# Output-projection scheduling in the last attention window: merged eight-pair tiles for two middle chunks, split tiles for the outer chunks, and the hand-over into the second FFN stream

A Trainium2 kernel in raw Bass for eight cores, reviewed for correctness before it was run.

## The reference

~~~python
import numpy as np
import jax
import jax.numpy as jnp
def _softmax(x, axis=-1):
    return jax.nn.softmax(x, axis=axis)
def _gelu(x):
    return jax.nn.gelu(x, approximate=True)
def _silu(x):
    return jax.nn.silu(x)
def _sigmoid(x):
    return jax.nn.sigmoid(x)
def _layernorm(x, axis=-1, eps=1e-5):
    m = jnp.mean(x, axis=axis, keepdims=True)
    v = jnp.var(x, axis=axis, keepdims=True)
    return (x - m) / jnp.sqrt(v + eps)
def _scatter_add(tgt, idx, src, axis=0):
    return tgt.at[idx].add(src)
def _segment_sum(src, seg, n):
    return jax.ops.segment_sum(src, seg, n)
kernel_name = 'mk_macaron_d1_jaxref_1024_a3c2a1'
def setup_inputs(seed: int = 0):
    np.random.seed(seed)
    _w = jnp.asarray
    def _L0_attn_setup():
        import jax, jax.numpy as jnp
        import numpy as np
        import math
        N_HEADS, D_HEAD, D_MODEL = (16, 64, 1024)
        B, S = (4, 2048)
        NEG_MASK = -100000.0
        key = jax.random.key(seed)
        ks = jax.random.split(key, 9)
        bound = math.sqrt(6.0 / (D_MODEL + D_HEAD))
        def w(k):
            return jax.random.uniform(k, (N_HEADS, D_MODEL, D_HEAD), jnp.float32, -bound, bound)
        return {'x': jax.random.normal(ks[0], (B, S, D_MODEL), jnp.float32), 'Q_w': w(ks[1]), 'Q_b': jnp.zeros((N_HEADS, D_HEAD), jnp.float32), 'K_w': w(ks[2]), 'K_b': jnp.zeros((N_HEADS, D_HEAD), jnp.float32), 'V_w': w(ks[3]), 'V_b': jnp.zeros((N_HEADS, D_HEAD), jnp.float32), 'O_w': jax.random.uniform(ks[4], (N_HEADS, D_HEAD, D_MODEL), jnp.float32, -bound, bound), 'O_b': jnp.zeros((D_MODEL,), jnp.float32)}
    _L0_attn_in = _L0_attn_setup()
    def _L0_ffn_setup():
        import jax, jax.numpy as jnp
        import numpy as np
        D_MODEL, D_FF, RANK = (1024, 4096, 256)
        B, S = (4, 4096)
        key = jax.random.key(seed)
        ks = jax.random.split(key, 7)
        return {'x': jax.random.normal(ks[0], (B, S, D_MODEL), dtype=jnp.float32), 'U1': jax.random.normal(ks[1], (D_MODEL, RANK), dtype=jnp.float32) * 0.02, 'V1': jax.random.normal(ks[2], (RANK, D_FF), dtype=jnp.float32) * 0.02, 'b1': jnp.zeros((D_FF,), dtype=jnp.float32), 'U2': jax.random.normal(ks[3], (D_FF, RANK), dtype=jnp.float32) * 0.02, 'V2': jax.random.normal(ks[4], (RANK, D_MODEL), dtype=jnp.float32) * 0.02, 'b2': jnp.zeros((D_MODEL,), dtype=jnp.float32)}
    _L0_ffn_in = _L0_ffn_setup()
    _d = {
        "L0_attn_x": _L0_attn_in["x"],
        "L0_attn_Q_w": _L0_attn_in["Q_w"],
        "L0_attn_Q_b": _L0_attn_in["Q_b"],
        "L0_attn_K_w": _L0_attn_in["K_w"],
        "L0_attn_K_b": _L0_attn_in["K_b"],
        "L0_attn_V_w": _L0_attn_in["V_w"],
        "L0_attn_V_b": _L0_attn_in["V_b"],
        "L0_attn_O_w": _L0_attn_in["O_w"],
        "L0_attn_O_b": _L0_attn_in["O_b"],
        "L0_ffn_U1": _L0_ffn_in["U1"],
        "L0_ffn_V1": _L0_ffn_in["V1"],
        "L0_ffn_b1": _L0_ffn_in["b1"],
        "L0_ffn_U2": _L0_ffn_in["U2"],
        "L0_ffn_V2": _L0_ffn_in["V2"],
        "L0_ffn_b2": _L0_ffn_in["b2"],
    }
    _x0 = _d["L0_attn_x"]
    _d["L0_attn_x"] = jax.random.normal(jax.random.fold_in(jax.random.key(seed), 1), (8, 2048, 1024), dtype=_x0.dtype)
    del _x0
    return _d
def reference(L0_attn_x, L0_attn_Q_w, L0_attn_Q_b, L0_attn_K_w, L0_attn_K_b, L0_attn_V_w, L0_attn_V_b, L0_attn_O_w, L0_attn_O_b, L0_ffn_U1, L0_ffn_V1, L0_ffn_b1, L0_ffn_U2, L0_ffn_V2, L0_ffn_b2):
    def _L0_attn_ref(x, Q_w, Q_b, K_w, K_b, V_w, V_b, O_w, O_b):
        import jax, jax.numpy as jnp
        import numpy as np
        import math
        N_HEADS, D_HEAD, D_MODEL = (16, 64, 1024)
        B, S = (4, 2048)
        NEG_MASK = -100000.0
        q = jnp.einsum('bpm,hmd->bphd', x, Q_w) + Q_b
        k = jnp.einsum('bpm,hmd->bphd', x, K_w) + K_b
        v = jnp.einsum('bpm,hmd->bphd', x, V_w) + V_b
        logits = jnp.einsum('bqhd,bkhd->bhqk', q, k) / math.sqrt(D_HEAD)
        s = logits.shape[-1]
        causal = jnp.triu(jnp.ones((s, s), dtype=bool), k=1)
        logits = jnp.where(causal, NEG_MASK, logits)
        scores = jax.nn.softmax(logits, axis=-1)
        attn = jnp.einsum('bhqk,bkhd->bqhd', scores, v)
        return jnp.einsum('bqhd,hdm->bqm', attn, O_w) + O_b
    def _L0_ffn_ref(x, U1, V1, b1, U2, V2, b2):
        import jax, jax.numpy as jnp
        import numpy as np
        D_MODEL, D_FF, RANK = (1024, 4096, 256)
        B, S = (4, 4096)
        P = jnp.einsum('bsd,dr->bsr', x, U1)
        H = jax.nn.gelu(jnp.einsum('bsr,rf->bsf', P, V1) + b1)
        Q = jnp.einsum('bsf,fr->bsr', H, U2)
        return jnp.einsum('bsr,rd->bsd', Q, V2) + b2
    x = L0_attn_x
    x = x + 0.5 * _L0_ffn_ref(_layernorm(x, axis=-1), L0_ffn_U1, L0_ffn_V1, L0_ffn_b1, L0_ffn_U2, L0_ffn_V2, L0_ffn_b2)
    x = x + _L0_attn_ref(_layernorm(x, axis=-1), L0_attn_Q_w, L0_attn_Q_b, L0_attn_K_w, L0_attn_K_b, L0_attn_V_w, L0_attn_V_b, L0_attn_O_w, L0_attn_O_b)
    x = x + 0.5 * _L0_ffn_ref(_layernorm(x, axis=-1), L0_ffn_U1, L0_ffn_V1, L0_ffn_b1, L0_ffn_U2, L0_ffn_V2, L0_ffn_b2)
    return x
~~~

## The kernel before

This version passed the check below.

Parts that the change does not touch are left out, as marked.

~~~python
import collections
import itertools
import numpy as np
import ml_dtypes
import concourse.bass as bass
import concourse.mybir as mybir
from concourse.bass_utils import run_bass_kernel_spmd
F32 = mybir.dt.float32
BF16 = mybir.dt.bfloat16
AF = mybir.ActivationFunctionType
OP = mybir.AluOpType
AX = mybir.AxisListType
S = 2048
D = 1024
NM = D // 128
NP = 8
RK = 256
DF = 4096
NF = DF // 128
TC = 512
NCH = S // TC
EPS = 1e-5
KB = 1024
C_B1, C_B2, C_QB, C_KB, C_OB, NCOL = 0, 32, 40, 48, 56, 64
class Queue:
    def __init__(self, nc, name):
        self.sem = nc.alloc_semaphore("q_" + name)
# ... lines 28 to 54 left out
class Landing:
    def __init__(self, nc, name):
        self.sem = nc.alloc_semaphore("d_" + name)
# ... lines 58 to 62 left out
def build_nc(debug=()):
    nc = bass.Bass("TRN2", target_bir_lowering=False, dynamic_dma_scratch_size=2048)
    def dram(name, shape, dt=F32, kind="ExternalInput"):
        return nc.dram_tensor(name, shape, dt, kind=kind).ap()
# ... lines 67 to 87 left out
    PE, ACT, DVE, POOL, SP = (Queue(nc, n) for n in ("pe", "act", "dve", "pool", "sp"))
    pos = [2176]
    def region(size):
        o = pos[0]
        pos[0] += size
        assert pos[0] <= 229344, pos[0]
        return o
    def at(name, shape, dt, off):
        return nc.alloc_sbuf_tensor_at(name, [128] + shape, dt, offset=off)
    R_X, R_YB, R_AT = region(64 * KB), region(32 * KB), region(32 * KB)
    R_V, R_QK, R_PT, R_W = region(24 * KB), region(24 * KB), region(8 * KB), region(16 * KB)
    R_SQ, R_RS, R_VAR = region(8 * KB), region(4 * KB), region(4 * KB)
    R_C = region(5 * KB)
    x = at("x", [NCH, NM, TC], F32, R_X)
    yb = at("yb", [NCH, NM, TC], BF16, R_YB)
    attn = at("attn", [NCH, NP, TC], BF16, R_AT)
    sq = at("sq", [NM, TC], BF16, R_SQ)
    rstd = at("rstd", [2, TC], F32, R_RS)
# ... lines 106 to 127 left out
    ps = nc.alloc_psum_tensor("ps", [128, 8, 512], F32)
    bank_free = {b: None for b in range(8)}
    ld_cb, ld_cf, ld_of, ld_cols, ld_vb = (Landing(nc, n) for n in ("cb", "cf", "of", "cols", "vb"))
    t_cb = ld_cb.load(SP, cbf[:, :, :], d_cb)
    ld_x = [[Landing(nc, f"x{c}{i}") for i in range(4)] for c in range(NCH)]
    t_x = [[None] * 4 for _ in range(NCH)]
    def load_x(c, i):
        t_x[c][i] = ld_x[c][i].load(SP, x[:, c, 2 * i:2 * i + 2, :], d_x[c, :, 2 * i:2 * i + 2, :])
# ... lines 136 to 139 left out
    def ln_square(q, i, src, ready, free, buf):
        o, a = buf[:, 2 * i:2 * i + 2, :], src[:, 2 * i:2 * i + 2, :]
        q.need(ready, free)
        if q is ACT:
            return q.do(lambda e: e.activation(o, a, AF.Square))
        return q.do(lambda e: e.tensor_tensor(o, a, a, OP.mult))
# ... lines 146 to 193 left out
    def ffn_v1(F, g):
# ... lines 195 to 198 left out
        PE.run(lambda e: e.matmul(ps[:, b, :], F["v1"][:, fc // 4, 0, 128 * (fc % 4):128 * (fc % 4 + 1)],
                                  F["pb"][:, c % 2, 0, :], start=True, stop=False))
        t = PE.do(lambda e: e.matmul(ps[:, b, :], F["v1"][:, fc // 4, 1, 128 * (fc % 4):128 * (fc % 4 + 1)],
                                     F["pb"][:, c % 2, 1, :], start=False, stop=True))
        if fc == NF - 1:
            F["pb_free"][c % 2] = t
# ... lines 205 to 228 left out
    def ffn_v2(F, c, m, b):
        PE.need(F["t_qm"][c], F["t_v2"], bank_free[b])
        PE.run(lambda e: e.matmul(ps[:, b, :], F["v2"][:, 0, 128 * m:128 * (m + 1)], F["qm"][:, c % 2, 0, :],
                                  start=True, stop=False))
        t = PE.do(lambda e: e.matmul(ps[:, b, :], F["v2"][:, 1, 128 * m:128 * (m + 1)], F["qm"][:, c % 2, 1, :],
                                     start=False, stop=True))
        if m == NM - 1:
            F["qm_free"][c % 2] = t
# ... lines 237 to 241 left out
    def new_ffn(**kw):
        F = dict(t_pb={}, t_gelu={}, t_u2={}, t_qm={}, pb_free=[None, None], qm_free=[None, None],
# ... lines 244 to 250 left out
    NST = 6
# ... lines 252 to 262 left out
    st_n = [0]
    def stage(src):
        i = st_n[0] % NST
        st_n[0] += 1
        SP.need(st_free[i])
        return i, ld_st[i].load(SP, stg[:, i, :], src)
    u1_st = [stage(d_u1[i].rearrange("p c r -> p (c r)")) for i in range(2)]
    for i in range(4):
        load_x(0, i)
# ... lines 272 to 275 left out
    def load_v1u2(j):
        w_in["v1", j] = stage(d_v1[j].rearrange("p a f -> p (a f)"))
        w_in["u2", j] = stage(d_u2[j].rearrange("p c r -> p (c r)"))
    def cast_v1u2(j):
        i, t = w_in["v1", j]
# ... lines 281 to 287 left out
    def load_v2():
        for r in range(2):
            w_in["v2", r] = stage(d_v2[r])
    def center_v2():
        F1["t_v2"], F1["t_v2r"] = [], []
# ... lines 293 to 307 left out
    def center_b2():
        DVE.need(t_b2h)
        t = DVE.do(lambda e: e.tensor_reduce(small[:, 37:38], b2h, AX.X, OP.add))
        PE.need(t, t_of, bank_free[6])
        t = PE.do(lambda e: e.matmul(ps[:, 6, 0:1], onef[:, :], small[:, 37:38], start=True, stop=True))
        DVE.need(t)
        t = DVE.do(lambda e: e.tensor_copy(mb2, ps[:, 6, 0:1]))
# ... lines 315 to 366 left out
    t_mu = {}
    ld_mu = [Landing(nc, f"mu{i}") for i in range(NCH)]
    def keep_mean(c, b, tok):
        DVE.need(tok, st_free[5] if c >= 2 else None)
        t_mu[c] = DVE.do(lambda e: e.tensor_copy(mu[c], ps[:, b, :]))
        bank_free[b] = [bank_free[b], t_mu[c]]
    L = {"sqf": sq_free, ("c", 0): cast0}
# ... lines 374 to 383 left out
    t_b2h = DVE.do(lambda e: e.tensor_scalar(b2h, cols[:, C_B2:C_B2 + 8], 0.5, None, OP.mult))
    t_yb = [None] * NCH
    sq1 = at("sq1", [NM, TC], BF16, R_W + 8 * KB)
    def ln1_prep(c, i):
# ... lines 388 to 400 left out
    def mean_out(c, b):
        PE.need(F1["t_qm"][c], F1["t_v2"], bank_free[b])
        PE.run(lambda e: e.matmul(ps[:, b, :], rmb[:, 0, :], qm[:, c % 2, 0, :], start=True, stop=False))
        t = PE.do(lambda e: e.matmul(ps[:, b, :], rmb[:, 1, :], qm[:, c % 2, 1, :], start=False, stop=True))
        F1["qm_free"][c % 2] = t
        DVE.need(t, F1["t_b2"], [F1["t_xin"][c, m] for m in range(NM)])
# ... lines 407 to 411 left out
    def ln2_tile(c, m, b):
        t = ffn_v2(F1, c, m, b)
        if m % 2:
            def square():
                L.setdefault(("s2", c), []).append(ln_square(ACT, m // 2, x[:, c], t, L["sqf"], sq))
            if c == NCH - 1:
                soon(1500, square)
            else:
# ... lines 420 to 432 left out
    def f1_break(c, banks):
        lo = 0 if c + 1 < NCH else 1
        hi = 2 if c >= 1 else 1
        t = ln_rstd(lo, hi, [L.get(("v", c + 1)), L.get(("v2", c - 1))])
        if c >= 1:
            L["r2", c - 1] = t
        if c + 1 < NCH:
            tk = u1_chunk(F1, c + 1, banks, yb[:, c + 1], None)
            L["u1", c + 1] = tk
# ... lines 442 to 455 left out
    for i in range(4):
        put(0, 18 + i, load_x, 2, i)
        put(1, 5 + i, load_x, 3, i)
    for i, s in enumerate((18, 20, 23, 26)):
        put(0, s, ln1_prep, 1, i)
    put(0, 28, ln1_stat, 1, 5, 6)
# ... lines 462 to 464 left out
    for m in range(NM):
        put(0, 4 + 3 * m, x_center, 0, m)
        for c in range(1, NCH):
            put(c, (0, 1, 2, 5, 8, 11, 20, 21)[m] if c > 1 else (4, 7, 10, 13, 16, 19, 20, 21)[m], x_center, c, m)
    for c in range(1, NCH):
        for m in range(8):
            put(c, (3 if c > 1 else 5) + (3 * m) // 2, ln2_tile, c - 1, m, (7, 5, 6)[m % 3])
        put(c, 15 if c > 1 else 17, mean_out, c - 1, 6)
        put(c, 17 if c > 1 else 18, ln2_stat, c - 1, 7)
        if c + 1 < NCH:
            for i in range(4):
                put(c, 14 + i, ln1_prep, c + 1, i)
# ... lines 477 to 480 left out
    def stream(F, chunks, head=()):
        n = chunks * NF
        for g in range(n + 2):
# ... lines 484 to 487 left out
            if g >= 2:
# ... lines 489 to 491 left out
                if u % NF:
                    ffn_u2(F, u)
        assert not extra, extra.keys()
    ld_sc = [Landing(nc, f"sc{i}") for i in range(4)]
    t_sc = []
# ... lines 497 to 501 left out
    V = [at(f"V{i}", [16, 2, 192], BF16, R_V + 12 * KB * i) for i in range(2)]
    QZ = [at(f"QZ{i}", [2, S], BF16, R_QK + 12 * KB * i) for i in range(2)]
    KM = [at(f"KM{i}", [S], BF16, R_QK + 12 * KB * i + 8 * KB) for i in range(2)]
# ... lines 505 to 510 left out
    LR = [at("LR0", [TC], F32, R_RS + 2 * KB), at("LR1", [TC], F32, R_VAR + 2 * KB)]
# ... lines 512 to 529 left out
    def run_due(upto=None):
        t = now[0] if upto is None else upto
        for a in [a for a in agenda if a[0] <= t]:
            agenda.remove(a)
            a[1]()
    def main_bank():
        ab_n[0] += 1
        return 6 + ab_n[0] % 2
    def side_bank():
        return 6 + (ab_n[0] + 1) % 2
    def w_load(i, src, free=None):
# ... lines 541 to 546 left out
    def qk_proj(p, which, ch, q=DVE, b=None):
        s = (p + 1) % 2
        b = main_bank() if b is None else b
        PE.need(t_w["qk"[which], p], t_yb[ch], bank_free[b])
        t = None
        for k in range(NM):
# ... lines 553 to 557 left out
            else:
                t = PE.do(f)
        if ch == NCH - 1:
            wq_free[which] = t
        if p == 0:
# ... lines 563 to 568 left out
        q.need(t, qk_free[s], t_cols)
        if p == 0 and which == 1:
            q.need(L["mud", 0 if ch < 2 else 1])
        toks = []
        if which == 0:
            for h in range(2):
                r = slice(64 * h, 64 * h + 64)
                toks.append(DVE.do(lambda e, r=r, h=h: e.tensor_scalar(
                    QZ[s][r, h, csl], ps[r, b, :], cols[r, C_QB + p:C_QB + p + 1], None, OP.add)))
        elif q is ACT:
            toks.append(ACT.do(lambda e: e.activation(
                KM[s][:, csl], ps[:, b, :], AF.Identity, bias=cols[:, C_KB + p:C_KB + p + 1])))
# ... lines 581 to 586 left out
        def squares():
            DVE.need(toks, nfree[n] if p or nfree[n] else st_free[3])
            if which == 0:
                for h in range(2):
# ... lines 591 to 601 left out
    def norm(p, which, ch, b=None):
        n, tn = L["n", p, which, ch]
        nsq, nfree = (nsq_b, nsqb_free) if p == 0 else (nsq_a, nsq_free)
        b = side_bank() if b is None else b
        PE.need(tn, bank_free[b])
        t = PE.do(lambda e: e.matmul(ps[:, b, :], blk2, nsq[:, n, :], start=True, stop=True))
        nfree[n] = t
        DVE.need(t)
# ... lines 610 to 628 left out
    def bound_out(p):
        b = side_bank()
        PE.need(L["u", p], bank_free[b], t_cf)
        for h in range(2):
            f = lambda e, h=h: e.matmul(ps[:, b, h:h + 1], sel[:, h, :], ucol[:, 3:4], start=True, stop=True)
            if h == 0:
                PE.run(f)
# ... lines 636 to 662 left out
    def bound0_out(cs):
        b, n = side_bank(), len(cs)
        v = uc0[:, cs[0]:cs[-1] + 1]
        PE.need(L["u0", cs[0]], bank_free[b], t_cf)
        for h in range(2):
            f = lambda e, h=h: e.matmul(ps[:, b, n * h:n * h + n], sel[:, h, :], v, start=True, stop=True)
            if h == 0:
                PE.run(f)
# ... lines 671 to 681 left out
    def v_proj(gr, kt0, b=None):
        b = main_bank() if b is None else b
        PE.need(t_w["v", gr], t_yb[kt0 // 4], bank_free[b])
        for kt in (kt0, kt0 + 1):
# ... lines 686 to 708 left out
    def norm_mid(p, main, which):
        u = 0
        for _ in main:
            yield 1
            u += 1
            if u == 4:
                for w, ch in which:
                    yield from norm(p, w, ch)
    def go(gen):
        for _ in gen:
            pass
# ... lines 720 to 734 left out
    def v_ones(i, k=None):
        POOL.need(st_free, L.get(("v1f", i)))
        v = V[i] if k is None else V[i][:, 4 * k:4 * k + 4]
        t_one.append(POOL.do(lambda e: e.memset(v[:, :, :, 64:128], 1.0)))
    def q_zeros(i):
# ... lines 740 to 774 left out
    put(2, 22, first_stage)
    put(2, 18, lambda: go(qk_proj(0, 0, 0, b=5)))
    put(2, 25, lambda: go(qk_proj(0, 1, 0, b=7)))
    put(2, 27, lambda: go(norm(0, 0, 0, 5)))
    put(2, 28, lambda: go(norm(0, 1, 0, 6)))
    put(2, 29, lambda: go(v_proj(0, 0, 7)))
    put(2, 31, lambda: go(v_proj(0, 2, 5)))
    put(3, 16, lambda: go(qk_proj(0, 0, 1, b=5)))
    put(3, 19, lambda: go(qk_proj(0, 1, 1, b=6)))
    put(3, 21, lambda: go(norm(0, 0, 1, 7)))
    put(3, 23, lambda: go(v_proj(0, 4, 5)))
    put(3, 24, lambda: go(norm(0, 1, 1, 6)))
    put(3, 27, bound0, (0, 1))
    put(3, 31, bound0_root, (0, 1))
    vslot_free = [t_one, t_one]
    stream(F1, NCH)
    POOL.need(F1["t_u2"][127], F1["t_gelu"][127])
    q_zeros(0)
    for b in range(3):
        bank_free[b] = [F1["t_gelu"][g] for g in range(125, 128) if g % 3 == b]
    def bridge():
        yield from v_proj(0, 6)
        for m in range(NM):
            if m == 1:
                yield from bound0_out((0, 1))
            ln2_tile(3, m, main_bank())
            yield 1
            yield 1
        mean_out(3, main_bank())
        L["v1f", 1] = [F1["qm_free"][1], L["mud", 2], L["mud", 3]]
        qk_free[0] = [t_z[2:], F1["qm_free"][1]]
        yield 1
        yield 1
        yield from qk_proj(0, 0, 2)
        if len(L["s2", 3]) < 4:
            run_due(1e12)
        b = main_bank()
        L["sqf"] = t = ln_sum(b, sq, L["s2", 3])
        def root():
# ... lines 814 to 821 left out
        soon(400, root)
        yield from qk_proj(0, 1, 2, ACT)
        yield from norm_mid(0, v_proj(0, 8), [(0, 2)])
        yield from norm_mid(0, v_proj(0, 10), [(1, 2)])
        bound0((2,))
        soon(1500, lambda: bound0_root((2,)))
        while t_yb[3] is None:
            run_due(agenda[0][0])
        yield from qk_proj(0, 0, 3)
        wqk_cast(1, 0)
        if ("u0", 2) not in L:
            run_due(1e12)
        yield from bound0_out((2,))
        yield from qk_proj(0, 1, 3, ACT)
        wqk_cast(1, 1)
        yield from norm_mid(0, v_proj(0, 12), [(0, 3)])
        yield from norm_mid(0, v_proj(0, 14), [(1, 3)])
        bound0((3,))
        soon(1500, lambda: bound0_root((3,)))
# ... lines 841 to 844 left out
    ORDER = [(0, 0), (1, 0), (0, 1), (1, 1), (2, 0), (2, 1), (3, 0), (3, 1)]
    ORDER7 = [(0, 0), (0, 1), (1, 0), (1, 1), (2, 0), (2, 1), (3, 0), (3, 1)]
    steps = []
    for p in range(NP):
        for it, (c, h) in enumerate(ORDER7 if p == NP - 1 else ORDER):
            n = 2 * c + 2
            for r in range(n):
# ... lines 852 to 856 left out
    LAG = 3
    def tile_cols(c, kt):
        return max(0, 128 * (kt - 4 * c))
    def qk_step(i):
# ... lines 861 to 870 left out
        for j in range(2):
            kt = 2 * r + j
            f = lambda e, j=j, kt=kt: e.matmul(
                ps[:, 2 * sl + j, lo:TC], KM[s][:, 128 * kt:128 * (kt + 1)],
                QZ[s][:, h, TC * c + lo:TC * (c + 1)], start=True, stop=True)
            if j == 0:
                PE.run(f)
# ... lines 878 to 889 left out
        if r >= n - 2:
# ... lines 891 to 893 left out
            L["pt", i] = POOL.do(lambda e, v=v: e.tensor_tensor(v, v, mask, OP.mult))
        if r == n - 1 and (i + 1 == len(steps) or steps[i + 1][0] != p):
            L["qkend", p] = t_e[i]
            qk_free[s] = t
    def av_step(i):
# ... lines 899 to 905 left out
        for j in range(2):
            kt = 2 * r + j
            lo = tile_cols(c, kt)
            f = lambda e, kt=kt, lo=lo, j=j: e.matmul(
                ps[:, b, lo:TC], V[gr % 2][:, kt, pr, 64 * h:64 * h + 128], pt[:, i % 4, j, lo:TC],
                start=(kt == 0), stop=(kt == 4 * c + 3), skip_group_check=True)
            if j == 0:
                PE.run(f)
# ... lines 914 to 921 left out
        ACT.need(t, LR_free[q])
        t_ln = ACT.do(lambda e: e.activation(LR[q][vr, :], ps[dr, b, :], AF.Ln))
        tn = []
        def invert():
            ACT.need(t_ln)
            tn.append(ACT.do(lambda e: e.activation(LR[q][vr, :], LR[q][vr, :], AF.Exp, scale=-1.0)))
        def multiply():
            DVE.need(tn, t_sc)
            td = DVE.do(lambda e: e.tensor_tensor(attn[vr, c, p, :], ps[vr, b, :], LR[q][vr, :], OP.mult))
            bank_free[b] = td
            LR_free[q] = td
            t_at[p, c, h] = td
        if i + 1 < len(steps) and steps[i + 1][4] == 2:
            invert()
            later.setdefault(i + LAG + 1, []).append(multiply)
        else:
            later.setdefault(i + LAG + 1, []).append(invert)
            later.setdefault(i + LAG + 2, []).append(multiply)
        if i + 1 == len(steps) or steps[i + 1][0] != p:
            if p % 2:
                vslot_free[gr % 2] = [t]
    def bound0_last():
        if ("u0", 3) not in L:
            run_due(1e12)
        yield from bound0_out((3,))
    def window(p):
        gr = p // 2 + 1
        new = p % 2 == 0 and gr < 4
        more = p + 2 < NP
        mains = [(lambda w=w, ch=ch: qk_proj(p + 1, w, ch)) for w in range(2) for ch in range(4)]
        if gr < 4:
            mains += [(lambda kt=kt: v_proj(gr, kt)) for kt in range(8 * (p % 2), 8 * (p % 2) + 8, 2)]
        if p == NP - 2:
            mains += [(lambda: o_most(*o_left.popleft())) for _ in range(3)]
        after = {}
        if new:
            def new_v():
                vb_load(gr)
                for j in range(2):
                    wv_load(gr, j)
            after[-1] = new_v
            after[3] = lambda: [wv_cast(gr, j) for j in range(2)]
        if more:
            after[4] = lambda: wqk_load(p + 2, 0)
            after[6] = lambda: wqk_cast(p + 2, 0)
            after[8] = lambda: wqk_load(p + 2, 1)
            after[10] = lambda: wqk_cast(p + 2, 1)
        if p == 0:
            yield from bridge()
        if -1 in after:
            after[-1]()
        pend, square_at, bank_at, root_at = list(range(8)), {}, 0.0, None
        def one_norm(n):
            nonlocal root_at, bank_at
            if ("n", p + 1, n // 4, n % 4) not in L:
                run_due(1e12)
            yield from norm(p + 1, n // 4, n % 4)
            bank_at = now[0] + 1300
            if n == 7:
                bound(p + 1)
                root_at = now[0] + 2700
        def small(n, u):
            nonlocal root_at
            if pend and now[0] >= max(bank_at, square_at.get(pend[0], 1e12)) and (u <= 5 or n >= 9):
                yield from one_norm(pend.pop(0))
            elif root_at is not None and ("u", p + 1) not in L and now[0] >= root_at:
                bound_root(p + 1)
                root_at += 1700
            elif root_at is not None and ("u", p + 1) in L and now[0] >= max(root_at, bank_at) and u <= 5:
                root_at = None
                yield from bound_out(p + 1)
        for n, mk in enumerate(mains):
            u = 0
            for _ in mk():
                yield 1
                u += 1
                if p == 0 and n == 0 and u == 7:
                    yield from bound0_last()
                elif u < 8:
                    yield from small(n, u)
            bank_at = now[0] + (2300 if n < 4 else 1500)
            if n < 8:
                square_at[n] = now[0] + (3800 if n < 4 else 2900)
            if n in after:
                after[n]()
        while pend:
            yield from one_norm(pend.pop(0))
        if ("b", p + 1) in L and ("u", p + 1) not in L:
            bound_root(p + 1)
        if p + 1 not in t_nb:
            yield from bound_out(p + 1)
        if gr < 4 and p % 2:
            L["vbuse", gr] = t_V[gr, 15]
    wo = at("wo", [NM, NP, 128], BF16, R_W)
    wos = at("wos", [3, NP, 128], F32, R_V)
    xb3 = [at("xb3a", [NM, TC], BF16, R_QK + 12 * KB), at("xb3b", [NM, TC], BF16, R_V)]
    u1c = at("u1c", [NM, RK], BF16, R_QK + 20 * KB)
    pb2 = at("pb2", [2, 2, TC], BF16, R_V + 8 * KB)
    v1c = at("v1c", [8, 2, 512], BF16, R_YB)
    u2c = at("u2c", [NF, RK], BF16, R_YB + 16 * KB)
    v2c = at("v2c", [2, D], BF16, R_V + 12 * KB)
    qm2 = at("qm2", [2, 2, TC], BF16, R_V + 16 * KB)
    hb2 = at("hb2", [4, TC], BF16, R_PT)
    ld_wo = [Landing(nc, f"wo{i}") for i in range(3)]
    F2 = new_ffn(b2=b2h, t_b2=t_b2h, u1=u1c, v1=v1c, u2=u2c, v2=v2c, hb=hb2, pb=pb2, qm=qm2)
    t_wo = [None] * NM
    t_x2 = [[None] * NM for _ in range(NCH)]
    wos_free = [None] * 3
    WO = (2, 3, 4, 5, 6, 7, 0, 1)
    def wo_load(n):
        SP.need(wos_free[n % 3], vslot_free[0])
        L["wo", n] = ld_wo[n % 3].load(SP, wos[:, n % 3], d_wo[WO[n]])
    def wo_cast(n):
        m = WO[n]
        DVE.need(L["wo", n], wv_free[0], w_stage_free, wq_free[m] if m < 2 else None)
        wos_free[n % 3] = t_wo[m] = DVE.do(lambda e: e.tensor_copy(wo[:, m], wos[:, n % 3]))
        if n + 3 < NM:
            wo_load(n + 3)
    def o_most(c, m):
        b = main_bank()
        PE.need(t_wo[m], bank_free[b])
        t = None
        for k in range(NP - 1):
            PE.need([t_at[k, c, h] for h in range(2)])
            f = lambda e, k=k: e.matmul(ps[:, b, :], wo[:, m, k, :], attn[:, c, k, :], start=(k == 0), stop=(k == NP - 2))
            if k < NP - 2:
                PE.run(f)
                yield 1
            else:
                t = PE.do(f)
        DVE.need(t, t_cols)
        bank_free[b] = DVE.do(lambda e: e.scalar_tensor_tensor(
            x[:, c, m, :], ps[:, b, :], cols[:, C_OB + m:C_OB + m + 1], x[:, c, m, :], OP.add, OP.add))
        yield 1
    def o_last(c, m, b=None):
        b = main_bank() if b is None else b
        PE.need(t_wo[m], bank_free[b], [t_at[NP - 1, c, h] for h in range(2)])
        t = PE.do(lambda e: e.matmul(ps[:, b, :], wo[:, m, NP - 1, :], attn[:, c, NP - 1, :], start=True, stop=True))
        DVE.need(t)
        t = DVE.do(lambda e: e.tensor_tensor(x[:, c, m, :], ps[:, b, :], x[:, c, m, :], OP.add))
        bank_free[b] = t
        t_x2[c][m] = t
        yield 1
    def ln3_cast(c, i):
        if ("c3", c) not in L:
            L["c3", c], L["s3", c] = [None] * 4, [None] * 4
        t = ln_cast(c, i, xb3[c % 2], t_x2[c][2 * i:2 * i + 2], L.get(("xb3f", c % 2)))
        L["c3", c][i] = t
        L["s3", c][i] = ln_square(POOL, i, xb3[c % 2], t, [nsq_free, L.get("sq3f")], sq)
    ln3_prep = ln3_cast
    def ffn2_weights():
        SP.need(L["ybend"], t_sc)
        F2["t_v1"] = [ld_sc[0].load(SP, v1c[:, :, :, :], s_v1)] * 8
        F2["t_u2w"] = [ld_sc[1].load(SP, u2c[:, :, :], s_u2)] * 8
        SP.need(L["qk6"])
        F2["t_u1"] = ld_sc[2].load(SP, u1c[:, :, :], s_u1)
    o_left = collections.deque((c, m) for c in range(NCH) for m in WO)
    O_GATE = (9, 17, 29)
    def window7():
        last = collections.deque((c, n) for c in range(NCH - 1) for n in range(NM))
        stage, since, k1 = 0, 0, {}
        while o_left or last or stage < 6:
            moved = False
            if last and rounds[0] >= O_GATE[last[0][0]] and (last[0][0] == 0 or stage >= 3):
                c, n = last.popleft()
                assert (c, WO[n]) not in o_left
                yield from o_last(c, WO[n])
                if n % 2 and c < 2:
                    ln3_cast(c, WO[n] // 2)
                if (c, n) == (0, NM - 1):
                    stage, since = 1, 0
                moved = True
            if stage == 1 and since >= 3:
                b1 = main_bank()
                k1["t1"] = ln_sum(b1, xb3[0], L["c3", 0])
                for m in range(NM):
                    yield 1
                k1["t1"] = ln_var1(0, b1, k1["t1"], None)
                stage, since, moved = 2, 0, True
            elif stage == 2 and since >= 2:
                b2 = main_bank()
                t2 = ln_sum(b2, sq, L["s3", 0])
                L["sq3f"] = t2
                for m in range(NM):
                    yield 1
                k1["v"] = ln_var2(0, b2, t2, k1["t1"])
                stage, since, moved = 3, 0, True
            elif stage == 3 and since >= 1:
                L["r3", 0] = ln_rstd(0, 1, k1["v"])
                F2["pb_free"][0] = wos_free
                L["xb3f", 0] = []
                stage, since = 4, 0
            elif stage in (4, 5) and since >= 2:
                b, m = main_bank(), stage - 4
                t = u1_half(F2, 0, m, b, xb3[0], None)
                for _ in range(NM):
                    yield 1
                u1_evict_half(F2, 0, m, b, t, L["r3", 0])
                L["xb3f", 0].append(t)
                stage, since, moved = stage + 1, 1, True
            if o_left and (len(o_left) > 2 or rounds[0] >= 40):
                yield from o_most(*o_left.popleft())
                since += 1
                moved = True
            if not moved:
                if rounds[0] >= 40:
                    since += 1
                else:
                    yield 0
    hooks = {(6, 4): lambda: [wo_load(n) for n in range(3)]}
    for n, k in enumerate(((6, 11), (6, 14), (6, 18), (6, 22), (6, 26), (6, 30), (7, 0), (7, 2))):
        hooks[k] = lambda n=n: wo_cast(n)
    hooks[7, 14] = ffn2_weights
    rounds = [0]
    win, acc, want, share = None, 0, 0, {}
    def spread(p, first, last, units):
        spare = []
        for k in range(first, last):
            i = 40 * p + k
            r, n = steps[i][3:5]
            act = 580 if r == n - 1 else 1020
            pe = 218 if r == n - 1 else 431
            for d, t in ((0, 600), (1, 620)):
                j = i - LAG - d
                if j >= 0 and steps[j][3] == steps[j][4] - 1:
                    act += t
            if i >= LAG:
                r, n = steps[i - LAG][3:5]
                pe += 218 if r == n - 1 else 380 if r == n - 2 else 431
            spare.append(act - pe)
        lo, hi = -2000.0, 8000.0
        for _ in range(60):
            mid = (lo + hi) / 2
            lo, hi = (mid, hi) if sum(max(0.0, mid + v) for v in spare) < 216.0 * units else (lo, mid)
        f = [max(0.0, hi + v) / 216.0 for v in spare]
        f = [0.5 * f[j] + 0.25 * (f[max(j - 1, 0)] + f[min(j + 1, len(f) - 1)]) for j in range(len(f))]
        return dict(zip(range(first, last), itertools.accumulate(f)))
    def pull(upto):
        nonlocal acc
        while acc < upto:
            got = next(win, None)
            if not got:
                return
            acc += got
            now[0] += 216 * got
            run_due()
    for i in range(len(steps) + LAG + 3):
        if i < len(steps):
            p, c, h, r, n, it = steps[i]
            k = i - 40 * p
            if k == 0:
                if win is not None:
                    pull(10 ** 6)
                if p == NP - 1:
                    L["ybend"] = wq_free
                    L["qk6"] = qk_free[1]
                    L["xb3f", 0] = qk_free[1]
                    L["xb3f", 1] = wos_free
                win = window(p) if p < NP - 1 else window7()
                acc = 0
                if p == 0:
                    share = {k: 13 + 4 * k if k < 4 else 25 + 6.5 * (k - 3) for k in range(12)}
                    share.update({k: 77 + v for k, v in spread(p, 12, 38, 19 + 96 + 9).items()})
                elif p < NP - 2:
                    share = spread(p, 0, 38, 96 + 9)
                elif p == NP - 2:
                    share = spread(p, 0, 40, 64 + 9 + 21)
                else:
                    share = spread(p, 0, 40, 7 * len(o_left) - 14 + 24 + 32)
            rounds[0] = k if p == NP - 1 else 0
            if (p, k) in hooks:
                hooks[p, k]()
            while p == 0 and c not in t_nb0:
                pull(acc + 1)
            qk_step(i)
            want = share.get(k, 0)
        elif i == len(steps):
            rounds[0] = 40
            for b in range(4):
                bank_free[b] = t_e[len(steps) - 1 - (1 if (len(steps) - 1) % 2 != b // 2 else 0)]
        for fn in later.pop(i, []):
            fn()
        tight = False
        if LAG <= i < len(steps) + LAG:
            j = i - LAG
            tight = steps[j][3] == 0 and j > 0 and steps[j - 1][4] == 2 and i < len(steps)
        if tight:
            pull(want)
        if LAG <= i < len(steps) + LAG:
            av_step(i - LAG)
        if i < len(steps) and not tight:
            pull(want)
        elif len(steps) <= i < len(steps) + LAG:
            pull(acc + 7)
    ACT.do(lambda e: e.activation(small[:, 25:26], epsc, AF.Gelu_apprx_tanh))
    go(win)
    for n, b in enumerate((6, 7, 4, 3, 5)):
        go(o_last(3, WO[n], b))
    F2["t_v2"] = None
    SP.need(t_av[len(steps) - 1], t_at[7, 3, 1])
    F2["t_v2"] = ld_sc[3].load(SP, v2c[:, :, :], s_v2)
    F2["qm_free"] = [[t_av[len(steps) - 1]], [t_av[len(steps) - 1]]]
    for g in range(-4, 0):
        F2["t_u2"][g] = t_av[len(steps) - 1]
    F2["pb_free"][1] = wos_free
    ld_out = Landing(nc, "out")
    mu2 = at("mu2", [2, TC], F32, R_V + 20 * KB)
    ld_mu2 = [Landing(nc, f"mu2{i}") for i in range(2)]
    t_mu2 = {}
    def mean_load(c):
        SP.need(L["mud", c], t_av[len(steps) - 1], [F2["t_xin"][c - 2, m] for m in range(NM)] if c >= 2 else None)
        t_mu2[c] = ld_mu2[c % 2].load(SP, mu2[:, c % 2, :], s_mu[c:c + 1, :].partition_broadcast(128))
    def mean_in(c, m):
        DVE.need(t_mu2[c], L["c3", c][m // 2], t_x2[c][m])
        F2["t_xin"][c, m] = DVE.do(lambda e: e.tensor_tensor(
            x[:, c, m, :], x[:, c, m, :], mu2[:, c % 2, :], OP.add))
    def out_tile(c, m, b):
        t = ffn_v2(F2, c, m, b)
        SP.need(t)
        ld_out.load(SP, d_out[c, :, m, :], x[:, c, m, :])
    def f2_stat(c, b1, b2):
        a = ln_sum(b1, xb3[c % 2], L["c3", c])
        b = ln_sum(b2, sq, L["s3", c])
        L["sq3f"] = b
        L["v3", c] = ln_var(0, b1, a, b2, b, F2["rstd0_free"])
    def f2_break(c):
        t = ln_rstd(0, 1, L["v3", c + 1])
        tk = u1_chunk(F2, c + 1, (6, 7), xb3[(c + 1) % 2], None)
        L["xb3f", (c + 1) % 2] = tk
        u1_evict(F2, c + 1, (6, 7), tk, t)
    extra = {}
    for n, b in ((5, 5), (6, 6), (7, 7)):
        put(0, n - 4, lambda n=n, b=b: go(o_last(3, WO[n], b)))
    for c in range(NCH):
        if c >= 1:
            for m in range(8):
                put(c, 4 + m, out_tile, c - 1, m, (7, 5, 6)[m % 3])
        if c + 1 < NCH:
            if c >= 1:
                for i in range(4):
                    put(c, 8 + 2 * i, ln3_prep, c + 1, i)
            put(c, 18, f2_stat, c + 1, 5, 6)
            put(c, 21, f2_break, c)
        put(c, 0, mean_load, c)
        for m in range(8):
            put(c, 22 + m, mean_in, c, m)
    stream(F2, NCH)
    for m in range(NM):
        out_tile(3, m, (5, 6, 7)[m % 3])
    SP.need((ld_out.sem, ld_out.n))
    with nc.Block() as blk:
        blk.sync(SP.play)
        blk.tensor(PE.play)
        blk.scalar(ACT.play)
        blk.vector(DVE.play)
        blk.gpsimd(POOL.play)
    return nc
def host_inputs(inputs):
    f = lambda n: np.asarray(inputs["L0_" + n])
    x = f("attn_x")
    def proj(w):
        w = w.transpose(1, 0, 2).reshape(NM, 128, NP, 128)
        return np.ascontiguousarray(w.transpose(2, 1, 0, 3))
    cols = np.zeros((128, NCOL), np.float32)
    for off, v in ((C_B1, f("ffn_b1")), (C_B2, f("ffn_b2")), (C_QB, f("attn_Q_b")), (C_KB, f("attn_K_b")),
                   (C_OB, f("attn_O_b"))):
        v = v.reshape(-1, 128).T
        cols[:, off:off + v.shape[1]] = v
    cbf = np.zeros((128, 4, 128), np.float32)
    cbf[:, 0] = 1.0 / D
    cbf[0:64, 1, 0:64] = 1.0
    cbf[64:128, 1, 64:128] = 1.0
    cbf[:, 2] = cbf[:, 3] = np.triu(np.ones((128, 128), np.float32))
    cf = np.zeros((128, 2, 128), np.float32)
    cf[0, 0, :] = -0.125
    cf[64, 1, :] = -0.125
    c = np.ascontiguousarray
    common = dict(
        u1=c(f("ffn_U1").reshape(2, 4, 128, RK).transpose(0, 2, 1, 3)),
# ... lines 1301 to 1303 left out
        wq=proj(f("attn_Q_w")), wk=proj(f("attn_K_w")), wv=proj(f("attn_V_w")),
        wo=c(f("attn_O_w").reshape(NP, 128, NM, 128).transpose(2, 1, 0, 3)),
        cols=cols, vb=c(f("attn_V_b").reshape(1, D)),
        cbf=cbf.astype(ml_dtypes.bfloat16), cf=cf, of=np.full((128, 128), 1.0 / D, np.float32))
    return [dict(common, x=c(x[b].reshape(NCH, TC, NM, 128).transpose(0, 3, 2, 1))) for b in range(8)]
def kernel(**inputs):
    in_maps = host_inputs(inputs)
    nc = build_nc()
    res = run_bass_kernel_spmd(nc, in_maps, core_ids=list(range(8)))
    out = np.empty((8, S, D), np.float32)
    for b in range(8):
        out[b] = res.results[b]["out"].transpose(0, 3, 2, 1).reshape(S, D)
    return out
~~~

## The change

Chunks 1 and 2 get their output projection as one eight-matmul accumulation (`o_tile(c, m, NP)`) once pair 7 of that chunk is done, which saves a separate VectorE add per tile. Chunks 0 and 3 keep the seven-plus-one split. Chunk 0's `o_last` tiles are slipped into the other spare PSUM bank while a longer tile runs, and chunk 3's are moved into the gaps of the second FFN stream. Two output tiles of each of chunks 0 and 1 are also moved later in that stream to balance TensorE and VectorE work.

~~~diff
--- before.py
+++ after.py
@@ -951,9 +951,9 @@
         mains = [(lambda w=w, ch=ch: qk_proj(p + 1, w, ch)) for w in range(2) for ch in range(4)]
         if gr < 4:
             mains += [(lambda kt=kt: v_proj(gr, kt)) for kt in range(8 * (p % 2), 8 * (p % 2) + 8, 2)]
         if p == NP - 2:
-            mains += [(lambda: o_most(*o_left.popleft())) for _ in range(3)]
+            mains += [(lambda: o_tile(*o_most.popleft())) for _ in range(3)]
         after = {}
         if new:
             def new_v():
                 vb_load(gr)
@@ -1036,26 +1036,29 @@
         DVE.need(L["wo", n], wv_free[0], w_stage_free, wq_free[m] if m < 2 else None)
         wos_free[n % 3] = t_wo[m] = DVE.do(lambda e: e.tensor_copy(wo[:, m], wos[:, n % 3]))
         if n + 3 < NM:
             wo_load(n + 3)
-    def o_most(c, m):
+    def o_tile(c, m, np=NP - 1):
         b = main_bank()
         PE.need(t_wo[m], bank_free[b])
         t = None
-        for k in range(NP - 1):
+        for k in range(np):
             PE.need([t_at[k, c, h] for h in range(2)])
-            f = lambda e, k=k: e.matmul(ps[:, b, :], wo[:, m, k, :], attn[:, c, k, :], start=(k == 0), stop=(k == NP - 2))
-            if k < NP - 2:
+            f = lambda e, k=k: e.matmul(ps[:, b, :], wo[:, m, k, :], attn[:, c, k, :], start=(k == 0), stop=(k == np - 1))
+            if k < np - 1:
                 PE.run(f)
                 yield 1
             else:
                 t = PE.do(f)
         DVE.need(t, t_cols)
-        bank_free[b] = DVE.do(lambda e: e.scalar_tensor_tensor(
+        t = DVE.do(lambda e: e.scalar_tensor_tensor(
             x[:, c, m, :], ps[:, b, :], cols[:, C_OB + m:C_OB + m + 1], x[:, c, m, :], OP.add, OP.add))
+        bank_free[b] = t
+        if np == NP:
+            t_x2[c][m] = t
         yield 1
     def o_last(c, m, b=None):
-        b = main_bank() if b is None else b
+        b = side_bank() if b is None else b
         PE.need(t_wo[m], bank_free[b], [t_at[NP - 1, c, h] for h in range(2)])
         t = PE.do(lambda e: e.matmul(ps[:, b, :], wo[:, m, NP - 1, :], attn[:, c, NP - 1, :], start=True, stop=True))
         DVE.need(t)
         t = DVE.do(lambda e: e.tensor_tensor(x[:, c, m, :], ps[:, b, :], x[:, c, m, :], OP.add))
@@ -1074,25 +1077,27 @@
         F2["t_v1"] = [ld_sc[0].load(SP, v1c[:, :, :, :], s_v1)] * 8
         F2["t_u2w"] = [ld_sc[1].load(SP, u2c[:, :, :], s_u2)] * 8
         SP.need(L["qk6"])
         F2["t_u1"] = ld_sc[2].load(SP, u1c[:, :, :], s_u1)
-    o_left = collections.deque((c, m) for c in range(NCH) for m in WO)
+    o_most = collections.deque((c, m) for c in (0, NCH - 1) for m in WO)
     O_GATE = (9, 17, 29)
+    O_END = 2
     def window7():
-        last = collections.deque((c, n) for c in range(NCH - 1) for n in range(NM))
-        stage, since, k1 = 0, 0, {}
-        while o_left or last or stage < 6:
+        full = collections.deque((c, m) for c in range(1, NCH - 1) for m in WO)
+        last = collections.deque(WO)
+        stage, since, k1, held = 0, 0, {}, collections.deque()
+        def last_one():
+            nonlocal stage, since
+            m = last.popleft()
+            assert (0, m) not in o_most
+            yield from o_last(0, m)
+            if m % 2:
+                ln3_cast(0, m // 2)
+            if not last:
+                stage, since = 1, 0
+        while o_most or full or last or held or stage < 6:
             moved = False
-            if last and rounds[0] >= O_GATE[last[0][0]] and (last[0][0] == 0 or stage >= 3):
-                c, n = last.popleft()
-                assert (c, WO[n]) not in o_left
-                yield from o_last(c, WO[n])
-                if n % 2 and c < 2:
-                    ln3_cast(c, WO[n] // 2)
-                if (c, n) == (0, NM - 1):
-                    stage, since = 1, 0
-                moved = True
-            if stage == 1 and since >= 3:
+            if stage == 1 and since >= 2:
                 b1 = main_bank()
                 k1["t1"] = ln_sum(b1, xb3[0], L["c3", 0])
                 for m in range(NM):
                     yield 1
@@ -1118,11 +1123,29 @@
                     yield 1
                 u1_evict_half(F2, 0, m, b, t, L["r3", 0])
                 L["xb3f", 0].append(t)
                 stage, since, moved = stage + 1, 1, True
-            if o_left and (len(o_left) > 2 or rounds[0] >= 40):
-                yield from o_most(*o_left.popleft())
+            while held and stage >= 3:
+                ln3_cast(1, held.popleft())
+            tile = None
+            if full and rounds[0] >= O_GATE[full[0][0]]:
+                c, m = full.popleft()
+                tile = o_tile(c, m, NP)
+            elif o_most and (len(o_most) > O_END or rounds[0] >= 40):
+                c, m = o_most.popleft()
+                tile = o_tile(c, m)
+            if tile is not None:
+                for u, _ in enumerate(tile):
+                    yield 1
+                    if u in (2, 5) and last and rounds[0] >= O_GATE[0] and (0, last[0]) not in o_most:
+                        yield from last_one()
+                if c == 1 and m % 2:
+                    held.append(m // 2)
                 since += 1
+                moved = True
+            elif last and rounds[0] >= O_GATE[0] and (0, last[0]) not in o_most:
+                main_bank()
+                yield from last_one()
                 moved = True
             if not moved:
                 if rounds[0] >= 40:
                     since += 1
@@ -1186,9 +1209,9 @@
                     share = spread(p, 0, 38, 96 + 9)
                 elif p == NP - 2:
                     share = spread(p, 0, 40, 64 + 9 + 21)
                 else:
-                    share = spread(p, 0, 40, 7 * len(o_left) - 14 + 24 + 32)
+                    share = spread(p, 0, 40, 7 * (len(o_most) - O_END) + 8 * 16 + 8 + 32)
             rounds[0] = k if p == NP - 1 else 0
             if (p, k) in hooks:
                 hooks[p, k]()
             while p == 0 and c not in t_nb0:
@@ -1211,13 +1234,11 @@
             av_step(i - LAG)
         if i < len(steps) and not tight:
             pull(want)
         elif len(steps) <= i < len(steps) + LAG:
-            pull(acc + 7)
+            pull(acc + 2)
     ACT.do(lambda e: e.activation(small[:, 25:26], epsc, AF.Gelu_apprx_tanh))
     go(win)
-    for n, b in enumerate((6, 7, 4, 3, 5)):
-        go(o_last(3, WO[n], b))
     F2["t_v2"] = None
     SP.need(t_av[len(steps) - 1], t_at[7, 3, 1])
     F2["t_v2"] = ld_sc[3].load(SP, v2c[:, :, :], s_v2)
     F2["qm_free"] = [[t_av[len(steps) - 1]], [t_av[len(steps) - 1]]]
@@ -1249,14 +1270,15 @@
         tk = u1_chunk(F2, c + 1, (6, 7), xb3[(c + 1) % 2], None)
         L["xb3f", (c + 1) % 2] = tk
         u1_evict(F2, c + 1, (6, 7), tk, t)
     extra = {}
-    for n, b in ((5, 5), (6, 6), (7, 7)):
-        put(0, n - 4, lambda n=n, b=b: go(o_last(3, WO[n], b)))
+    for n, (g, b) in enumerate(((3, 5), (4, 6), (5, 7), (6, 5), (22, 5), (22, 6), (23, 7), (23, 5))):
+        put(0, g, lambda n=n, b=b: go(o_last(3, WO[n], b)))
     for c in range(NCH):
         if c >= 1:
             for m in range(8):
-                put(c, 4 + m, out_tile, c - 1, m, (7, 5, 6)[m % 3])
+                put(c, 4 + m if m < 6 else 16 + m if c + 1 < NCH else 4 + m, out_tile, c - 1, m,
+                    (7, 5, 6)[m % 3] if m < 6 or c + 1 == NCH else 5)
         if c + 1 < NCH:
             if c >= 1:
                 for i in range(4):
                     put(c, 8 + 2 * i, ln3_prep, c + 1, i)
~~~

## The check

The check is the build for the chip, then a run in the instruction-level simulator with its race detector on. The run must end, and the outputs must be finite and agree with the reference within bounds. The ways it can end:

A. it passes
B. a data race: two accesses to the same memory (SBUF, PSUM or DRAM) that nothing orders, a PSUM bank conflict among them
C. a semaphore race: a wait that different increments can meet, or an increment or clear that is not ordered with a wait and can change what the wait sees
D. deadlock or hang: instructions wait on each other for ever, whether the build finds the cycle, the simulator stops, or the run times out
E. NaN or inf turns up in an output or on the way
F. wrong values: finite, but they differ from the reference by more than the check allows
G. a read of memory that was never written or still holds another tile's data, or an access out of bounds
H. the build refuses the kernel: no space, an operand or instruction that the hardware rules do not allow, or a check of the builder such as low-precision accumulation
I. the chip stops the program with an error

## The review, before the run

**Deadlock.** Every `need` in the changed code names a token already emitted, so emission order is a valid execution order. `window7` also terminates: once `rounds[0]` is 40, `since` rises without a yield, and `held` drains at `stage >= 3`.

**`t_at` entries exist when read.** In pair 7, chunk 0 ends at k=3, chunk 1 at k=11 and chunk 2 at k=23. `multiply` runs five steps later, at 8, 16 and 28. `O_GATE = (9, 17, 29)` covers all three.

Chunk 3's seven-pair tiles now come early and need `t_at[6,3,1]`. Step 279 is followed by a step with n=2, so its `multiply` lands at k=3. The share total is 7·11+128+8+32 = 245, the same as before. Solving `spread` by hand gives about 34 units by k=4 and 42 by k=5. The five remaining chunk-0 tiles use 35 units, so chunk 3 starts at k=5. The last `wo_cast`, at (7,2), also precedes tile (0,1), which starts near unit 28.

**`last_one` against a tile still in flight.** `(0, last[0]) not in o_most` is also true for a tile that was popped but has not finished. `o_last` could then publish `t_x2` before the tile's own add. At k=9 about 62 units are done and every chunk-0 tile was over by 35, so this cannot happen at this pace.

**Banks 6 and 7.**
- `o_tile` takes `main_bank()`, and a nested `o_last` takes `side_bank()`, which is the other bank.
- Both wait on `bank_free[b]`, and both set it after the VectorE read.
- In the trailing branch, `main_bank()` only flips parity, so the `o_last` tiles alternate banks.
- The statistics stages start only when `last` is empty, so no side use overlaps `b1` or `b2`.

**x read-modify-write on VectorE.** `o_last` reads an x that `o_tile` wrote on the same engine, with only `DVE.need(t)`. The order comes through TensorE.
- In the window, `bank_free[b]` is a VectorE token later than every chunk-0 `o_tile` add.
- In the stream, tiles (3,0) and (3,1) finish in `go(win)`, after `t_at[7,3,1]`, so that token does not cover them.
- Their `o_last` calls at g=23 wait on bank 7, freed by the `u1_evict` of g=21, and on bank 5, freed by the `o_last` of g=22. Both frees come after those adds.

**LN3 inputs.** `t_x2[1][m]` and `t_x2[2][m]` are set when `np == NP`. Pairs finish even then odd in `WO`. Chunk 1 casts wait in `held` until stage 3, when `L["sq3f"]` is set, so `sq` is not overwritten while chunk 0's sums read it. `xb3[1]` is guarded by `wos_free`, whose last entry is written at (7,2).

**Stream.**
- `f2_stat` uses banks 5 and 6 at g=18, and `f2_break` uses 6 and 7 at g=21. The new tiles at 22 and 23 follow both and wait on `bank_free`.
- `t_x2[3]` is complete at g=23; its first reader is `ln3_prep(3, …)` at g=72.
- `out_tile` m=6,7 moves to 22,23 for c=1,2. m=7 is still last, so `qm_free` is set at the right point, long before that `qm2` slot is rewritten.
- The visible F2 buffers do not overlay `attn` or `wo`, so late `o_last` reads are intact.

**Least trusted place.** The five pre-stream `o_last` calls, which used banks 4 and 3 and waited for the final `t_at`, are gone. The first `ffn_u2` at g=3 now follows attention directly on what appear to be banks 3 and 4. It must wait on `bank_free[3]` (set from `t_e`) and `bank_free[4]` (set by `multiply`). That function is not shown. After F1 the code resets only banks 0–2 by hand, which implies the U2 eviction maintains the `bank_free` entries for the other two; a matching wait at the start of each accumulation is the natural counterpart.

**Numerics and build.** Chunks 1 and 2 sum eight pairs in fp32 PSUM and add the bias once; chunks 0 and 3 keep the old arithmetic. `np` shadows numpy only inside `o_tile`. `o_left` has no visible leftover use. No new SBUF is allocated.

Chances: A 0.87, B 0.06, C 0.01, D 0.01, E 0.005, F 0.02, G 0.01, H 0.01, I 0.005.
Forecast: A

## The result

The version passed the check. It also gave the right result on a Trainium2 chip.

## An earlier try

An earlier version of this change failed with a data race:

~~~text
RaceCondition: Single-core race (core 0)
READ(sq_46) without proper synchronization with prior op WRITE(sq_46) which is Pool instruction #175, but this READ is only synchronized with Pool instructions through #173.
Prior Instruction I-8912 :  PL TensorTensor out=[dt.bfloat16@sq_46_set+1024:[[4096, 128], [1, 1024]]] in=[dt.bfloat16@xb3b_86_set+1024:[[4096, 128], [1, 1024]], dt.bfloat16@xb3b_86_set+1024:[[4096, 128], [1, 1024]]] op=AluOpType.mult  update:S[q_pool]++1
Current Instruction I-4396 :  PE Matmult out=[dt.float32@ps_set+3584:[[4096, 128], [1, 512]]] in=[dt.bfloat16@sq_46_set+1024:[[4096, 128], [1, 512]], dt.bfloat16@cb_49_set:[[512, 128], [1, 128]]] start_tensor_calc=False stop_tensor_calc=False tile_size=(128, 128) tile_position=(0, 0) 
~~~

From that version to this one:

~~~diff
--- before.py
+++ after.py
@@ -1078,29 +1078,29 @@
         F2["t_u2w"] = [ld_sc[1].load(SP, u2c[:, :, :], s_u2)] * 8
         SP.need(L["qk6"])
         F2["t_u1"] = ld_sc[2].load(SP, u1c[:, :, :], s_u1)
     o_most = collections.deque((c, m) for c in (0, NCH - 1) for m in WO)
     O_GATE = (9, 17, 29)
     O_END = 2
     def window7():
         full = collections.deque((c, m) for c in range(1, NCH - 1) for m in WO)
         last = collections.deque(WO)
-        stage, since, k1 = 0, 0, {}
+        stage, since, k1, held = 0, 0, {}, collections.deque()
         def last_one():
             nonlocal stage, since
             m = last.popleft()
             assert (0, m) not in o_most
             yield from o_last(0, m)
             if m % 2:
                 ln3_cast(0, m // 2)
             if not last:
                 stage, since = 1, 0
-        while o_most or full or last or stage < 6:
+        while o_most or full or last or held or stage < 6:
             moved = False
             if stage == 1 and since >= 2:
                 b1 = main_bank()
                 k1["t1"] = ln_sum(b1, xb3[0], L["c3", 0])
                 for m in range(NM):
                     yield 1
                 k1["t1"] = ln_var1(0, b1, k1["t1"], None)
                 stage, since, moved = 2, 0, True
             elif stage == 2 and since >= 2:
@@ -1118,32 +1118,34 @@
                 stage, since = 4, 0
             elif stage in (4, 5) and since >= 2:
                 b, m = main_bank(), stage - 4
                 t = u1_half(F2, 0, m, b, xb3[0], None)
                 for _ in range(NM):
                     yield 1
                 u1_evict_half(F2, 0, m, b, t, L["r3", 0])
                 L["xb3f", 0].append(t)
                 stage, since, moved = stage + 1, 1, True
+            while held and stage >= 3:
+                ln3_cast(1, held.popleft())
             tile = None
             if full and rounds[0] >= O_GATE[full[0][0]]:
                 c, m = full.popleft()
                 tile = o_tile(c, m, NP)
             elif o_most and (len(o_most) > O_END or rounds[0] >= 40):
                 c, m = o_most.popleft()
                 tile = o_tile(c, m)
             if tile is not None:
                 for u, _ in enumerate(tile):
                     yield 1
                     if u in (2, 5) and last and rounds[0] >= O_GATE[0] and (0, last[0]) not in o_most:
                         yield from last_one()
                 if c == 1 and m % 2:
-                    ln3_cast(1, m // 2)
+                    held.append(m // 2)
                 since += 1
                 moved = True
             elif last and rounds[0] >= O_GATE[0] and (0, last[0]) not in o_most:
                 main_bank()
                 yield from last_one()
                 moved = True
             if not moved:
                 if rounds[0] >= 40:
                     since += 1
~~~

## Why

**Squares of chunk 1 in `sq`, which the earlier try decides.** In the window, `sq` holds chunk 0's squares until stage 2 sums them with `t2 = ln_sum(b2, sq, L["s3", 0])`. `ln3_cast` writes chunk 1's squares into the same buffer. Its only guard against that reader is `[nsq_free, L.get("sq3f")]`, and in the window the token appears only at `L["sq3f"] = t2`, directly after the sum.

In the kernel before, chunk 1 could not reach the cast too early because of `(last[0][0] == 0 or stage >= 3)`. The rewrite dropped that test. The earlier try called `ln3_cast(1, m // 2)` as soon as a pair of tiles ended.

The report fits that path. The Pool write reads `xb3b`, which is `xb3[1]`, an odd chunk. Its offset 1024 is 2 × 512, so `i` is 1, and the first pair of `WO` is tiles 2 and 3. The matmul writes at 3584, which is 7 × 512, so bank 7. `f2_stat` sums squares in bank 6, so the reader is stage 2, whose bank comes from `main_bank()`.

The token must have been absent, since otherwise the write would have waited for the sum. The write was therefore issued in code order before the sum, and the only squares that the sum waited for were chunk 0's.

A further wait on the read would not have been a cure. It would have made the sum read chunk 1's squares for tiles 2 and 3. That variant was not run.

The present version restores the order with `held.append(m // 2)` and `while held and stage >= 3:`. Stage becomes 3 only in the branch that sets `L["sq3f"]`, so every chunk-1 square now waits for the sum. The loop condition's `or held` keeps `window7` from ending with casts still owed, before `f2_stat` needs all of `L["s3", 1]`.

**Merged tiles.** `if np == NP:` publishes `t_x2[c][m]` for chunks 1 and 2, which no longer pass through `o_last`. Without that line, `ln3_cast` and `mean_in` would get `None` and take no wait from it on the final add. Not run.

**Two adds into one x tile.** `o_last` reads x that `o_tile` wrote on VectorE. The Trainium skill's page "VectorE: DVE Perf Modes" says that engine order alone does not make such a read safe. Here TensorE first waits on `bank_free[b]`, a later VectorE token where the review traced it, and then VectorE waits on TensorE through `DVE.need(t)`.

**Banks 6 and 7.** A nested `o_last` takes `side_bank()`, the bank that the running `o_tile` does not hold. The trailing branch calls `main_bank()` only to flip the parity. Had `o_last` kept `main_bank()`, each nested call would itself have flipped the parity. The call at `u` 2 would take the other bank, but a second call at `u` 5 would take the running tile's own bank, whose `bank_free` token is older than that tile, and its `start=True` matmul would overwrite the open sum. No such run is shown.

**What stays open.** `(0, last[0]) not in o_most` is also true for a tile that is popped but unfinished. No test in the code excludes that case; by the review's hand estimate the pace of the window, about 35 units of chunk-0 work against about 62 done at k=9, keeps `o_last` behind. The pass is consistent with that for this schedule. The waits of the first `ffn_u2` on its banks are in lines left out above; the clean race check and the right results are the evidence for them. No run without `or held` is shown.

## On a chip

The race detector judges the waits as written, while the chip's own timing is left to a run; the Trainium skill's page "PSUM — Partial Sum Buffer" says that two engines meeting in one bank and quadrant are not arbitrated and can return wrong data. Here a Trainium2 run gave the right result, which gives no sign of such a meeting in that run.

## The review in hindsight

The forecast was right. The step that decided it was "Chunk 1 casts wait in `held` until stage 3, when `L["sq3f"]` is set, so `sq` is not overwritten while chunk 0's sums read it." That is the exact spot where the earlier try raced, and the ordering it names is the one that closes it.

The weighting was uneven. This point got one sentence under LN3 inputs, while the least trust went to the banks of the first `ffn_u2`. The deleted test `(last[0][0] == 0 or stage >= 3)` in the diff marked the removed guard and deserved its own check.

The opening claim, "Every `need` in the changed code names a token already emitted", speaks of the changed code and of deadlock alone. The `L.get("sq3f")` in `ln3_cast`, which the diff leaves as it was, may return `None`, and `need` then imposes nothing. A missing token cannot cause a deadlock, but it is how the race arose.

## What to carry to other kernels

When a rewrite removes a condition from a scheduling loop, list what that condition ordered and find the line that orders it now. A guard fetched with `.get(...)` is only as good as the issue order: if the writer is issued before the reader that creates the token, no wait on that reader is made. For a buffer shared by successive chunks, check that the next chunk's write is issued after the last read of the previous chunk and waits on it, since a wait on that write added to the reader would make it read the wrong chunk.
